# A change to a kernel

A Trainium2 kernel in raw Bass. Each change is traced through the code before it is run; then its result is given, and at the end why.

## The inputs

The reference program's inputs, by name, type and shape:

~~~text
L0_attn_x: float32 [2, 1024, 128]
L0_attn_time_decay: float32 [128]
L0_attn_time_first: float32 [128]
L0_attn_w_tk: float32 [128, 128]
L0_attn_w_tv: float32 [128, 128]
L0_attn_w_tr: float32 [128, 128]
L0_attn_w_ck: float32 [128, 512]
L0_attn_w_cv: float32 [512, 128]
L0_attn_w_cr: float32 [128, 128]
L0_attn_ln1_g: float32 [128]
L0_attn_ln1_b: float32 [128]
L0_attn_ln2_g: float32 [128]
L0_attn_ln2_b: float32 [128]
L0_attn_mix_k: float32 [1, 1, 128]
L0_attn_mix_v: float32 [1, 1, 128]
L0_attn_mix_r: float32 [1, 1, 128]
L0_attn_cmix_k: float32 [1, 1, 128]
L0_attn_cmix_r: float32 [1, 1, 128]
L0_ffn_gw1: float32 [32, 128]
L0_ffn_gb1: float32 [32]
L0_ffn_gw2: float32 [8, 32]
L0_ffn_gb2: float32 [8]
L0_ffn_qWm: float32 [128, 128]
L0_ffn_qU: float32 [8, 128, 16]
L0_ffn_qS: float32 [8, 16]
L0_ffn_qV: float32 [8, 16, 128]
L0_ffn_qb: float32 [128]
L0_ffn_kWm: float32 [128, 128]
L0_ffn_kU: float32 [8, 128, 16]
L0_ffn_kS: float32 [8, 16]
L0_ffn_kV: float32 [8, 16, 128]
L0_ffn_kb: float32 [128]
L0_ffn_vWm: float32 [128, 128]
L0_ffn_vU: float32 [8, 128, 16]
L0_ffn_vS: float32 [8, 16]
L0_ffn_vV: float32 [8, 16, 128]
L0_ffn_vb: float32 [128]
L0_ffn_oWm: float32 [128, 128]
L0_ffn_oU: float32 [8, 128, 16]
L0_ffn_oS: float32 [8, 16]
L0_ffn_oV: float32 [8, 16, 128]
L0_ffn_ob: float32 [128]
~~~

## The kernel

This version passes the check below. Parts that the changes do not touch are left out, as marked.

~~~python
import concourse.bass as bass
from concourse import mybir
from contextlib import ExitStack
B, T, C = 2, 1024, 128
P = 128
TILES = B * T // P
CHUNK = 512
CHUNKS = B * T // CHUNK
HEADS, HD = 16, 8
# ... lines 10 to 18 stand in the diff
OPENING = A_PLACES + 2 * LEAD_UNITS
OPENING_TURN = 36
TURN_STEP = 5
# ... lines 22 to 28 stand in the diff
FILL_JOBS.update({38: [("mixed", 6)], 40: [("mixed", 7)], 42: [("mixed", 8)]})
# ... lines 30 to 35 left out
EARLY = P - 2 * HD
SETS = 4
QUARTERS, QT = 4, 256
GAP = 26
STEPS = PAIRS * KEY_TILES
PRODUCT_STEP = {"mean": 26, "var": 28, "cr": 35, "ck0": 36, "ck1": 37, "ck2": 38, "ck3": 39, "cv": 42}
# ... lines 42 to 44 left out
SCALE = float(HD) ** -0.5
COLS = ["ln1_g", "ln1_b", "ln2_g", "ln2_b", "mix_k", "mix_v", "mix_r", "cmix_k", "cmix_r",
        "decay", "first", "qb", "kb", "qS", "kS", "vS", "oS"]
MATS = ["qW", "kW", "vW", "oW", "qV", "kV", "vV", "oV", "qU", "kU", "vU", "oU",
# ... lines 49 to 55 stand in the diff
        def sb(name, shape, dt=F32):
            return ctx.enter_context(nc.sbuf_tensor(name, shape, dt))
        def sem(name):
            return ctx.enter_context(nc.semaphore(name))
        col_sb = sb("col_sb", [P, len(COLS)])
        mat_sb = sb("mat_sb", [P, len(MATS), P])
# ... lines 62 to 68 left out
        kept_v = sb("kept_v", [P, CHUNKS, CHUNK])
        kept_gate = sb("kept_gate", [P, CHUNKS, CHUNK])
        xn_tok = sb("xn_tok", [P, TILES, C])
        xnT = sb("xnT", [P, B, T])
# ... lines 73 to 79 stand in the diff
        rstd = sb("rstd", [P, TILES])
# ... lines 81 to 84 left out
        qb_s = sb("qb_s", [P, 1])
# ... lines 86 to 96 left out
        sg = sb("sg", [P, 4, B])
# ... lines 98 to 120 stand in the diff
            i = COLS.index(name)
            return col_sb[:, i:i + 1]
        def mat(name):
            return mat_sb[:, MATS.index(name), :]
# ... lines 125 to 133 left out
        late_part = sem("late_part")
        late_split = sem("late_split")
        h2_carried = sem("h2_carried")
# ... lines 137 to 143 stand in the diff
        pv_done = sem("pv_done")
# ... lines 145 to 150 left out
        zeros_ok = sem("zeros_ok")
# ... lines 152 to 154 left out
        keys_set = sem("keys_set")
# ... lines 156 to 159 left out
        max_part = sem("max_part")
        shift_diff = sem("shift_diff")
# ... lines 162 to 168 stand in the diff
        pp_less_k = sem("pp_less_k")
        weights_ready = sem("weights_ready")
        ev_ready = sem("ev_ready")
        den_ready = sem("den_ready")
        y_terms = sem("y_terms")
        log_den = sem("log_den")
        log_both = sem("log_both")
        acc_ready = sem("acc_ready")
        num_ready = sem("num_ready")
        rec_ready = sem("rec_ready")
        ry_ready = sem("ry_ready")
        x1_ready = sem("x1_ready")
# ... lines 181 to 226 left out
        recip_ready = sem("recip_ready")
        neg_ident_ok = sem("neg_ident_ok")
        rows_cleared = sem("rows_cleared")
        row_of_set = sem("row_of_set")
        rows_ps = sem("rows_ps")
        q_rows_kept = sem("q_rows_kept")
        k_rows_kept = sem("k_rows_kept")
# ... lines 234 to 248 left out
        left_ps = [sem(f"left_ps{j}") for j in range(CHUNKS)]
# ... lines 250 to 256 stand in the diff
        attn_in = [sem(f"attn_in{b}") for b in range(B)]
        k_all, v_all, gate_all = ([t[:, n, :] for n in range(CHUNKS)] for t in (kept_k, kept_v, kept_gate))
        k_of, v_of, gate_of = (t[:, :, :].rearrange("p (b h) t -> p b (h t)", b=B)
                               for t in (kept_k, kept_v, kept_gate))
        xn_spare = xn_tok[:, :, :].rearrange("p (n k) c -> p n (k c)", n=CHUNKS)
        of_hT = hT[:, :, :].rearrange("p b t -> p (b t)")
        (w2, ln_s, den, ecr) = (xn_spare[:, n, :].rearrange("p (b t) -> p b t", b=B) for n in range(CHUNKS))
# ... lines 264 to 278 stand in the diff
        ctx_out_T = [xnT[:, n // 2, CHUNK * (n % 2):CHUNK * (n % 2 + 1)] for n in range(CHUNKS)]
        mix_slot += [RT[:, n // 2, CHUNK * (n % 2):CHUNK * (n % 2 + 1)] for n in range(CHUNKS)]
# ... lines 281 to 286 stand in the diff
            return ctx_sb[:, 1, 2 * P * i:2 * P * (i + 1)].rearrange("c (k p) -> c k p", p=P)
# ... lines 288 to 307 left out
        def jobs_at(step):
            here = [(name, q) for q in range(QUARTERS) for name, t in PRODUCT_STEP.items() if q * GAP + t == step]
# ... lines 310 to 313 left out
        for step in range(STEPS):
# ... lines 315 to 329 left out
        def released(at):
# ... lines 331 to 334 left out
                        "cv": (gated, q + 1), "mixed": (kvr_read, q + 1), "values": (v_read, q + 1), "out": (final_ready, q + 1)}
# ... lines 336 to 341 stand in the diff
            for p in range(PAIRS):
# ... lines 343 to 346 left out
        def _(sp):
            def head_parts(p, e, t):
                head, b = (2 * p + e) % HEADS, 2 * p // HEADS
# ... lines 350 to 370 stand in the diff
                             V[:, bass.ds(p, 1), :, :].rearrange("p o k (e d) -> p (o k e) d", e=2)
                             ).then_inc(v_in[s % 2], 16)
            def store_ctx(p, s):
                sp.wait_ge(ctx_copied, p + 2)
                sp.dma_start(ctx_dram[bass.ds(p, 1), :, :].rearrange("o r t -> (o r) t"), ctx_sb[:, s % 2, :]
                             ).then_inc(ctx_out[s % 2], 16)
            xv = x.rearrange("b (n p k) c -> (b n) p k c", p=P, k=CHUNK // P)
            for n in (0, 2):
                sp.dma_start(x_sb[:, 4 * n:4 * n + 4, :], xv[n]).then_inc(x_in[n], 16)
# ... lines 380 to 398 stand in the diff
                    sp.dma_start(w_last[g:g + HD, h, :], w_eff[EARLY + HD * e:EARLY + HD * (e + 1), 3, 1, :]
                                 ).then_inc(last_in, 16)
            def load_contexts(b, heads):
                for s in range(2):
                    sp.wait_ge(ctx_out[s], 16 * ((b * (PAIRS // 2) + heads // 2 + 1 - s) // 2) + 1)
# ... lines 404 to 422 stand in the diff
                if step != 1:
                    return
                if p + 3 < PAIRS:
                    if p + 3 == PAIRS // 2:
                        sp.wait_ge(late_split, CHUNKS)
                    sp.wait_ge(b_ready, p * 16 + 1)
                    load_pair(p + 3, (p + 3) % SETS, heads=(0,))
                if p + 1 < PAIRS:
                    if p + 1 == PAIRS // 2:
# ... lines 432 to 438 stand in the diff
            program(one_step)
            ov = out.rearrange("b (n p k) c -> (b n) p k c", p=P, k=CHUNK // P)
            for n in range(2):
                sp.wait_ge(final_ready, n + 1)
                sp.dma_start(ov[n], x_sb[:, 4 * n:4 * n + 4, :]).then_inc(out_done, 16)
            for i in range(2):
                sp.wait_ge(final_ready, 2 + 2 * i + 1)
# ... lines 446 to 448 left out
        def _(pool):
# ... lines 450 to 456 left out
            g.memset(neg_ident[:, :], 0.0).then_inc(consts, 1)
            g.memset(mean_w[:, :], 1.0 / C).then_inc(mean_w_ok, 1)
# ... lines 459 to 476 stand in the diff
            g.memset(v_op[:, :, :, :, HD:HD + 1], 1.0).then_inc(v_set, 1)
            for b in range(B):
                of_b = slice(TILES // B * b, TILES // B * (b + 1))
                pool.wait_ge(moments_ready, TILES // B * (b + 1))
                pool.wait_ge(rstd_sq, b + 1)
                g.tensor_tensor(rstd2[:, of_b], rstd2[:, of_b], moments[:, of_b, 1], ALU.mult
                                ).then_inc(var2_ready, 1)
# ... lines 484 to 489 stand in the diff
                    "p (k o) -> p k o", o=1).to_broadcast([P, CHUNK // P, C]), ALU.mult).then_inc(h_tok_ready, 1)
# ... lines 491 to 493 left out
            pool.wait_ge(x_transposed, CHUNKS)
# ... lines 495 to 498 left out
            def mix_tokens(u):
                n = CHUNK_ORDER[u]
                for m in range(3 * u, 3 * u + 3):
                    pool.wait_ge(h_scaled, m + 1)
                    g.tensor_tensor(mix_slot[m], mix_slot[m], shifted(n, 1), ALU.add).then_inc(h_mixed, 1)
            def bias_v(n):
                here = V[:, 8 * (n // 2):8 * (n // 2) + 8, 4 * (n % 2):4 * (n % 2) + 4, :]
                pool.wait_ge(v_read, n + 1)
                g.tensor_tensor(here, here, vb_ob[:, 0:1, :].rearrange("p o (r w) -> p r o w", w=2 * HD).to_broadcast(
# ... lines 508 to 535 stand in the diff
                if t == 1:
                    if q == 2:
                        pool.wait_ge(kvr_read, 3 * CHUNKS)
                        pool.wait_ge(gate_ready, CHUNKS)
                    if q > 0:
                        pool.wait_ge(acc_ready, 2 * q)
                        pool.wait_ge(x1_ready, q)
# ... lines 543 to 558 stand in the diff
                    g.tensor_tensor(d3[:, :, :], d3[:, :, :], ln_s[:, :, :], ALU.add).then_inc(pp_less_k, 1)
                    pool.wait_ge(pp_less_k, q + 1)
                    clip(lo_u, -FAR, 0.0)
                    clip(hi_u, 0.0, FAR)
                if t == 14:
                    clip(lo_y, -FAR, col("first"))
# ... lines 565 to 590 stand in the diff
                if t == 31:
# ... lines 592 to 594 left out
                    g.tensor_tensor(h2_ends[:, :, 0], h2_ends[:, :, QT], zero_c[:, 0:1].to_broadcast([P, B]),
                                    ALU.add).then_inc(h2_carried, 1)
# ... lines 597 to 655 left out
        def _(act):
# ... lines 657 to 692 left out
            a.activation(gexp[:, :], logits[:, :], ACT.Exp, bias=neg_top[:, 0:1]).then_inc(gexp_ready, 1)
            act.wait_ge(var2_ready, B)
            a.activation(rstd2[:, :], rstd2[:, :], ACT.Ln, bias=eps_c[:, 0:1]).then_inc(log_var2, 1)
# ... lines 696 to 698 left out
            a.activation(mat("qW"), mat("qW"), ACT.Copy, scale=SCALE).then_inc(q_scaled, 1)
# ... lines 700 to 726 stand in the diff
                a.activation(hT[:, n // 2, 1 + CHUNK * (n % 2):1 + CHUNK * (n % 2 + 1)], bank(h_bank(u)), ACT.Identity,
                             bias=col("ln1_b"), scale=col("ln1_g")).then_inc(h_ready, 1)
            def keep_v(n, src):
                act.wait_ge(v_ps, n + 1)
                here = V[:, 8 * (n // 2):8 * (n // 2) + 8, 4 * (n % 2):4 * (n % 2) + 4, :]
# ... lines 732 to 771 left out
            keep_kvr(5, bank(kvr_bank(5)))
            keep_gate(0)
            keep_gate(1)
            for j in range(CHUNKS):
# ... lines 776 to 783 stand in the diff
            def branch(t, q):
                if t in (5, 6):
                    d, w = ((d1, w1), (d2, w2))[t - 5]
                    act.wait_ge(exponents, q * 3 + t - 4)
                    a.activation(w[:, :, :], d[:, :, :], ACT.Exp, bias=col("decay")).then_inc(decays_ready, 1)
# ... lines 789 to 791 left out
                if 14 <= t < 18:
                    weight, sign, bias = weights[t - 14]
# ... lines 794 to 827 left out
            def exps(p, step):
                for h in range(2):
                    act.wait_ge(b_ready, p * 16 + 2 * step + h + 1)
                    a.activation(probs[:, (2 * step + h) % 4, :, :], banks[:, 2 * h:2 * h + 2, :],
# ... lines 832 to 837 stand in the diff
                now = p * KEY_TILES + step
# ... lines 839 to 864 left out
                              x_sb[:, 12 + 2 * i:14 + 2 * i, :]).then_inc(out_done, 16)
# ... lines 866 to 872 stand in the diff
                                    ALU.subtract, ALU.mult).then_inc(xn_ready, 1)
# ... lines 874 to 928 left out
            def add_main(i):
                dve.wait_ge(weff_ps, i + 1)
                at, half = WEFF_AT[i]
                v.tensor_tensor(w_eff[:, i, :, :], bank(at)[:, B * P * half:B * P * (half + 1)].rearrange(
                    "p (b o) -> p b o", b=B), mat("qkvo"[i] + "W").rearrange("p (u o) -> p u o", u=1).to_broadcast(
                    [P, B, P]), ALU.add).then_inc(weff_ready, 1)
# ... lines 935 to 939 left out
# ... lines 940 to 975 stand in the diff
                                    ).then_inc(centred2, 1)
                if t == PRODUCT_STEP["cv"]:
                    dve.wait_ge(cr_ready, q + 1)
                    dve.wait_ge(cv_ps, q + 1)
                    v.tensor_tensor(flat(gx), ring_bank(ring.index(("job", "cv", q))), flat(ecr), ALU.mult
                                    ).then_inc(gated, 1)
# ... lines 982 to 996 stand in the diff
                dve.wait_ge(final_ps, n + 1)
                here = x_sb[:, 4 * n:4 * n + 4, :].rearrange("p k c -> p (k c)")
                v.tensor_tensor(here, here, src, ALU.add).then_inc(final_ready, 1)
            def read_place(at):
# ... lines 1001 to 1005 left out
# ... lines 1006 to 1012 stand in the diff
# ... lines 1013 to 1030 left out
            for i in range(2):
                for n in (2, 3):
                    dve.wait_ge(final_ps, 2 + 2 * i + n - 1)
                    here = x_sb[:, 4 * n + 2 * i:4 * n + 2 * i + 2, :].rearrange("p k c -> p (k c)")
                    v.tensor_tensor(here, here, out_bank(n, i)[:, 0:2 * P], ALU.add).then_inc(final_ready, 1)
        @block.tensor
        def _(pe):
            mm = nc.tensor.matmul
# ... lines 1039 to 1045 stand in the diff
                last.then_inc(x_transposed, 1)
            for n in range(CHUNKS):
# ... lines 1048 to 1054 left out
            for h in range(CHUNKS // B):
                last = mm(banks[0:GATE_H, 4, 0:B], gw1_sb[:, :], of_b[:, h, :], start=(h == 0), stop=(h == 1))
# ... lines 1057 to 1071 left out
            def project(j):
                t, n = part_bank(j, 0)
                mm(bank(j), w_eff[:, t, 0, :], columns_of(xnT, n), start=True, stop=True).then_inc(left_ps[j], 1)
# ... lines 1075 to 1081 stand in the diff
            expert_weights(1)
# ... lines 1083 to 1088 left out
            take_part(0, 0)
# ... lines 1090 to 1102 stand in the diff
                    pe.wait_ge(q_rows_kept if fill_bank(name) < 2 else k_rows_kept, 2)
# ... lines 1104 to 1110 left out
            def turn_h(u):
# ... lines 1112 to 1114 left out
                for k in range(CHUNK // P):
                    last = nc.tensor.transpose(token_tiles(bank(h_bank(u)))[:, k, :], h_tok[:, 4 * n + k, :], ident[:, :])
                last.then_inc(h_transposed, 1)
            def values_of(n, dst):
                pe.wait_ge(weff_ready, 3)
                for k in range(CHUNK // P):
                    at = CHUNK * (n % 2) + P * k
                    last = mm(dst[:, P * k:P * k + P], xnT[:, n // 2, at:at + P], w_eff[:, 2, n // 2, :],
                              start=True, stop=True)
                last.then_inc(v_ps, 1)
            def mix_product(m, dst):
                pe.wait_ge(rest_in, 16)
                pe.wait_ge(h_mixed, m + 1)
                mm(dst, mat("t" + "kvr"[m % 3]), mix_slot[m], start=True, stop=True).then_inc(kvr_ps, 1)
            def project_late(j):
                t, n = part_bank(j, 1)
# ... lines 1131 to 1148 stand in the diff
                if at >= 3:
                    pe.wait_ge(*released(at - 3))
                e, c, h = place_of(k)
                if n == 0 and k == 0:
# ... lines 1153 to 1167 stand in the diff
                    pe.wait_ge(late_read, CHUNKS)
# ... lines 1169 to 1190 left out
            def project_ctx(n, dst, tiles=range(CHUNK // P)):
                rows = P if n < 2 else EARLY
# ... lines 1193 to 1198 left out
            def product(at):
# ... lines 1200 to 1223 left out
                elif name == "cv":
                    for i in range(4):
                        pe.wait_ge(kk_ready, q * 4 + i + 1)
                        last = columns(mat(f"cv{i}"), flat(kk[i]), start=(i == 0), stop=(i == 3))
                    last.then_inc(cv_ps, 1)
                else:
                    pe.wait_ge(mixed, q * 2 + 2)
                    columns(mat(name), flat(mix_in[1])).then_inc(ck_ps, 1)
# ... lines 1232 to 1243 stand in the diff
                    pe.wait_ge(turn_read, 1)
                pe.wait_ge(b_read, p * 16 + 2 * step + 2)
                for e in range(2):
                    for h in range(2):
                        g = 32 * (2 * e + h)
                        last = mm(banks[g:g + 32, PV_BANK, :], v_op[:, s % 2, step, e, :],
                                  probs[:, (2 * step + h) % 4, e, :], start=(step == 0), stop=True,
                                  skip_group_check=True)
                last.then_inc(pv_done, 1)
            def one_step(p, step):
                s, (ahead, behind, jobs) = p % SETS, step_ring[p * KEY_TILES + step]
# ... lines 1255 to 1261 stand in the diff
                for at in behind:
# ... lines 1263 to 1314 left out
    col_of.update(decay=arr(a + "time_decay"), first=arr(a + "time_first"), qb=arr(f + "qb"), kb=arr(f + "kb"))
# ... lines 1316 to 1343 left out
~~~

## The check

Each version is built for the chip and then run in the instruction-level simulator with its race detector on. The run must end, and the outputs must be finite and agree with the reference within bounds. A version can fail by a data race, a semaphore race, a deadlock, NaN or inf, wrong values, a read of memory that it has not written, or a refusal by the build. The simulator fills memory that was never written with NaN and refuses most reads of bytes that still belong to an earlier tile.

## Change 1, to the kernel above

~~~diff
--- before.py
+++ after.py
@@ -10,9 +10,9 @@
 EXPERTS, RANK, GATE_H = 8, 16, 32
 PAIRS = B * HEADS // 2
 KEY_TILES = T // P
-PARTS = 3
+PARTS = 2
 HALF = 64
-MAX_ROW = 32
+MAX_ROW = PARTS * PARTS * HD
 UNITS = 16
 LEAD_UNITS = 7
 A_PLACES = 2 * UNITS
@@ -22,7 +22,6 @@
 PV_BANK, A_BANK = 4, 5
 WEFF_AT = ((5, 0), (6, 0), (7, 0), (7, 1))
 CHUNK_ORDER = (0, 2, 1, 3)
-K_PARTS = (3, 3, 2)
 FILL_JOBS = {2: [("turn", 0), ("turn", 1)], 5: [("turn", 2), ("turn", 3)], 9: [("values", 0)], 12: [("values", 1)]}
 FILL_JOBS.update({15 + 2 * m: [("mixed", m)] for m in range(6)})
 FILL_JOBS.update({26: [("late", 0)], 28: [("late", 1)], 30: [("late", 2)], 31: [("late", 3)]})
@@ -49,7 +48,7 @@
         "tk", "tv", "tr", "cr", "ck0", "ck1", "ck2", "ck3", "cv0", "cv1", "cv2", "cv3"]
 MOE = 12
 def build(nc, x, cols, mats, rows, gw1, gb1, gw2, gb2, out):
-    F32, BF16 = mybir.dt.float32, mybir.dt.bfloat16
+    F32, F32R = mybir.dt.float32, mybir.dt.float32r
     ALU, ACT, AX = mybir.AluOpType, mybir.ActivationFunctionType, mybir.AxisListType
     ctx = ExitStack()
     with ctx:
@@ -73,7 +72,7 @@
         hT = sb("hT", [P, B, 1 + T])
         RT = sb("RT", [P, B, T])
         ident = sb("ident", [P, P])
-        neg_ident = sb("neg_ident", [P, P], BF16)
+        neg_ident = sb("neg_ident", [P, P])
         mean_w = sb("mean_w", [P, P])
         stats = sb("stats", [P, TILES, 6])
         moments = sb("moments", [P, TILES, 2])
@@ -98,23 +97,18 @@
         u_s = sb("u_s", [P, 4, B, P])
         w_eff = sb("w_eff", [P, 4, B, P])
         work = sb("work", [P, 2, CHUNKS, CHUNK])
-        parts = sb("parts", [P, 2, PARTS, CHUNKS, CHUNK], BF16)
-        ctx_T, den_T = (parts[:, t, 0:2, :, :].rearrange("p i n t -> p (i n t)").bitcast(F32).rearrange(
-            "p (n t) -> p n t", t=CHUNK) for t in range(2))
+        parts = sb("parts", [P, 2, PARTS, CHUNKS, CHUNK])
+        ctx_T, den_T = ([t[:, n, :] for n in range(CHUNKS)] for t in (kept_v, kept_gate))
         V = sb("V", [P, PAIRS, KEY_TILES, 2 * HD])
-        q_main = sb("q_main", [P, SETS, T], BF16)
-        k_main = sb("k_main", [P, SETS, T], BF16)
-        q_tail = sb("q_tail", [P, 2, T], BF16)
-        k_tail = sb("k_tail", [P, 2, T], BF16)
-        quarter_in = sb("quarter_in", [P, CHUNKS, CHUNK])
+        q_main = sb("q_main", [P, SETS, T])
+        k_main = sb("k_main", [P, SETS, T])
+        ones_rows = sb("ones_rows", [P, 1])
         v_op = sb("v_op", [P, 2, KEY_TILES, 2, 32])
         probs = sb("probs", [P, 4, 2, CHUNK])
         half_max = sb("half_max", [P, 2, KEY_TILES * 2 * 2])
         max_left = sb("max_left", [P, 2, KEY_TILES * 2])
-        max_op = sb("max_op", [P, 2, PARTS, 32], BF16)
-        w_last = sb("w_last", [P, 2, P])
-        max_rows = sb("max_rows", [32 * PARTS, 2, P], BF16)
-        ctx_sb = sb("ctx_sb", [P, 2, CHUNK])
+        max_op = sb("max_op", [P, 2, PARTS, 32])
+        max_rows = sb("max_rows", [32 * PARTS, 2, P])
         ctx_dram = nc.dram_tensor("ctx_dram", [PAIRS, P, CHUNK], F32).ap()
         banks = ctx.enter_context(nc.psum_tensor("banks", [P, 8, CHUNK], F32))
         def col(name):
@@ -137,7 +131,6 @@
         ctx_copied = sem("ctx_copied")
         moe_in = sem("moe_in")
         rest_in = sem("rest_in")
-        cleared = sem("cleared")
         v_ready = sem("v_ready")
         v_set = sem("v_set")
         b_ready = sem("b_ready")
@@ -162,7 +155,6 @@
         scaled_diff = sem("scaled_diff")
         mixed = sem("mixed")
         carried = sem("carried")
-        windows = sem("windows")
         run_max_ready = sem("run_max_ready")
         exponents = sem("exponents")
         log_sum = sem("log_sum")
@@ -250,7 +242,7 @@
         part_ready = [sem(f"part_ready{j}") for j in range(CHUNKS)]
         x_in = [sem(f"x_in{n}") for n in range(CHUNKS)]
         main_in = [[sem(f"main_in{s}{e}") for e in range(2)] for s in range(SETS)]
-        tail_in = [sem(f"tail_in{s}") for s in range(2)]
+        ones_in = sem("ones_in")
         v_in = [sem(f"v_in{s}") for s in range(2)]
         max_in = [sem(f"max_in{s}") for s in range(2)]
         ctx_out = [sem(f"ctx_out{s}") for s in range(2)]
@@ -264,15 +256,16 @@
         (d1, d2, d3, w1) = (work[:, 1, n, :].rearrange("p (b t) -> p b t", b=B) for n in range(CHUNKS))
         kk = [work[:, 0, n, :].rearrange("p (b t) -> p b t", b=B) for n in range(CHUNKS)]
         (x1, xc2, sq2) = (of_hT[:, CHUNK * n:CHUNK * (n + 1)].rearrange("p (b t) -> p b t", b=B) for n in range(3))
-        (k_q, v_q, gate_q, x_q) = (quarter_in[:, n, :].rearrange("p (b t) -> p b t", b=B) for n in range(CHUNKS))
         last_r, last_T = work[:, 1, 0, :], work[:, 1, 1, :]
-        lo_u, hi_u, lo_y, hi_y, ev, num, rec = d1, d2, w1, w2, k_q, ln_s, den
+        lo_u, hi_u, lo_y, hi_y, num, rec = d1, d2, w1, w2, ln_s, den
         rs2, dh, gx = sq2, sq2, ecr
         mix_in = [xc2, dh]
         of_u = u_s[:, :, :, :].rearrange("p i b o -> p (i b o)")
+        ctx_sb = of_u.rearrange("p (s t) -> p s t", s=2)
+        w_last = mat_sb[:, 8:10, :]
         of_mats = mat_sb[:, 0:8, :].rearrange("p m c -> p (m c)")
         late = [of_u[:, 0:CHUNK], of_u[:, CHUNK:], of_mats[:, 0:CHUNK], of_mats[:, CHUNK:]]
-        row_of = quarter_in[0:2 * HD, 0, 0:PARTS * P].bitcast(BF16).rearrange("r (t i m) -> r t i m", t=2, i=PARTS)
+        row_of = q_main[:, SETS - 1, 0:CHUNK].rearrange("r (t i m) -> r t i m", t=2, i=PARTS)
         h_tok = work[:, 0, :, :].rearrange("p n (k c) -> p (n k) c", c=C)
         h_shift = [xn_spare[:, n, :] for n in range(CHUNKS)]
         mix_slot = [work[:, 1, n, :] for n in range(CHUNKS)]
@@ -281,6 +274,8 @@
         mix_slot += [work[:, 0, n, :] for n in range(CHUNKS)]
         run = sb("run", [P, 4, B, QT + 1])
         run_max, run_sum, run_acc, h2 = (run[:, i, :, :] for i in range(4))
+        def exact(t):
+            return t.bitcast(F32R)
         def bank(i):
             return banks[:, i, :]
         def last_columns(i):
@@ -336,6 +331,8 @@
             return taken_by[name] if name in taken_by else (relu_ready, q * 4 + int(name[2:]) + 1)
         def out_bank(n, i):
             return bank(2) if (n, i) == (3, 1) else ring_bank(len(ring) + 2 * (n - 2) + i)
+        def quarter(t, q):
+            return t[:, :, QT * q:QT * (q + 1)]
         def quarters_at(step):
             return [(step - q * GAP, q) for q in reversed(range(QUARTERS)) if step >= q * GAP]
         def program(one_step):
@@ -350,21 +347,15 @@
                 return parts[HD * head:HD * head + HD, t, :, 2 * b:2 * b + 2, :].rearrange("d i n t -> d i (n t)")
             def load_pair(p, s, heads=(0, 1)):
                 for e in heads:
-                    for i, used in enumerate(K_PARTS):
-                        here = slice(HALF * e + PARTS * HD * i, HALF * e + PARTS * HD * i + used * HD)
-                        sp.dma_start(q_main[here, s, :], head_parts(p, e, 0)[:, i:i + 1, :].to_broadcast([HD, used, T])
+                    for i in range(PARTS):
+                        here = slice(HALF * e + PARTS * HD * i, HALF * e + PARTS * HD * (i + 1))
+                        sp.dma_start(q_main[here, s, :], head_parts(p, e, 0)[:, i:i + 1, :].to_broadcast([HD, PARTS, T])
                                      ).then_inc(main_in[s][e], 16)
-                        sp.dma_start(k_main[here, s, :], head_parts(p, e, 1)[:, 0:used, :]
-                                     ).then_inc(main_in[s][e], 16)
-            def load_tails(p, s):
-                for e in range(2):
-                    last = slice(HALF * e, HALF * e + HD)
-                    sp.dma_start(q_tail[last, s, :], head_parts(p, e, 0)[:, 2, :]).then_inc(tail_in[s], 16)
-                    sp.dma_start(k_tail[last, s, :], head_parts(p, e, 1)[:, 2, :]).then_inc(tail_in[s], 16)
+                        sp.dma_start(k_main[here, s, :], head_parts(p, e, 1)).then_inc(main_in[s][e], 16)
             def place_max(p, s, some=range(PARTS)):
                 sp.wait_ge(turn_read, p + 1)
                 for i in some:
-                    sp.dma_start(q_tail[MAX_ROW + i:MAX_ROW + i + HALF + 1:HALF, s % 2, :],
+                    sp.dma_start(q_main[MAX_ROW + i:MAX_ROW + i + HALF + 1:HALF, s, :],
                                  max_rows[32 * i + 16:32 * i + 32, s % 2, :]).then_inc(max_in[s % 2], 16)
             def stage_v(p, s):
                 sp.dma_start(v_op[:, s % 2, :, :, :].rearrange("p k e w -> p (k e) w")[:, :, 0:HD],
@@ -380,19 +371,21 @@
             sp.wait_ge(x_in[2], 16)
             sp.dma_start(mat_sb[:, 0:MOE, :], mats[:, 0:MOE, :]).then_inc(moe_in, 16)
             sp.dma_start(mat_sb[:, MOE:, :], mats[:, MOE:, :]).then_inc(rest_in, 16)
-            sp.wait_ge(cleared, 1)
-            sp.wait_ge(keys_set, 1)
             for j in range(CHUNKS):
                 sp.wait_ge(part_ready[j], PARTS)
-            load_tails(0, 0)
             load_pair(1, 1)
+            sp.wait_ge(k_rows_kept, 2)
+            for e in range(2):
+                here = slice(HALF * e + MAX_ROW, HALF * e + MAX_ROW + PARTS)
+                sp.dma_start(k_main[here, 1:, :], k_main[here, 0:1, :].to_broadcast([PARTS, SETS - 1, T])
+                             ).then_inc(ones_in, 16)
             load_pair(2, 2)
             sp.wait_ge(v_ready, 2)
             sp.wait_ge(v_set, 2)
             stage_v(0, 0)
-            place_max(0, 0, range(2))
+            place_max(0, 0, range(1))
             sp.wait_ge(weff_ready, 4)
-            sp.wait_ge(zeros_ok, 1)
+            sp.wait_ge(zeros_ok, 2)
             for e in range(2):
                 for h in range(2):
                     g = 32 * (2 * e + h)
@@ -404,19 +397,17 @@
                 for hs in range(2):
                     at = (b * (HEADS // 2) * 4 + hs) * 32 * CHUNK
                     head_step = 2 * 32 * CHUNK
-                    sp.dma_start(den_T[0:HD * heads, 2 * b + hs, :], bass.AP(
+                    sp.dma_start(den_T[2 * b + hs][0:HD * heads, :], bass.AP(
                         ctx_dram.tensor, at + HD * CHUNK, [[head_step, heads], [0, HD], [1, CHUNK]])
                     ).then_inc(attn_in[b], 16)
-                    sp.dma_start(ctx_T[0:HD * heads, 2 * b + hs, :], bass.AP(
+                    sp.dma_start(ctx_T[2 * b + hs][0:HD * heads, :], bass.AP(
                         ctx_dram.tensor, at, [[head_step, heads], [CHUNK, HD], [1, CHUNK]])
                     ).then_inc(attn_in[b], 16)
             def one_step(p, step):
                 if step == 0 and p > 0:
                     store_ctx(p - 1, (p - 1) % SETS)
                 if step == 0 and p == PAIRS - 2:
-                    for s in range(SETS):
-                        for e in range(2):
-                            sp.wait_ge(main_in[s][e], (PAIRS // SETS - (s == 0)) * 96)
+                    sp.wait_ge(x1_ready, QUARTERS)
                     load_contexts(0, HEADS)
                 if step == 0 and p == PAIRS - 1:
                     load_contexts(1, HEADS - 2)
@@ -432,7 +423,6 @@
                         sp.wait_ge(v_ready, CHUNKS)
                     sp.wait_ge(pv_done, p * 8 + 1)
                     stage_v(p + 1, (p + 1) % SETS)
-                    load_tails(p + 1, (p + 1) % 2)
                     place_max(p + 1, (p + 1) % SETS)
                 if p + 3 < PAIRS:
                     load_pair(p + 3, (p + 3) % SETS, heads=(1,))
@@ -459,18 +449,21 @@
             pool.wait_ge(consts, 3)
             g.affine_select(out=lower[:, :, :], in_=lower[:, :, :], compare_op=ALU.is_gt, fill=0.0, base=0,
                             pattern=[[1, EXPERTS], [-1, EXPERTS]], channel_multiplier=0).then_inc(lower_ok, 1)
-            g.affine_select(out=neg_ident[:, :], in_=neg_ident[:, :], compare_op=ALU.not_equal, fill=-1.0, base=0,
+            g.affine_select(out=exact(neg_ident[:, :]), in_=neg_ident[:, :], compare_op=ALU.not_equal, fill=-1.0, base=0,
                             pattern=[[-1, P]], channel_multiplier=1).then_inc(neg_ident_ok, 1)
             g.memset(zero_c[:, :], 0.0)
-            g.memset(w_last[:, :, :], 0.0)
             g.memset(max_op[:, :, :, :], 0.0).then_inc(zeros_ok, 1)
             g.memset(hT[:, :, 0:1], 0.0)
             g.memset(run[:, 0, :, QT:QT + 1], NEG_INF)
             g.memset(run[:, 1, :, QT:QT + 1], 1.0)
             g.memset(run[:, 2:4, :, QT:QT + 1], 0.0).then_inc(run_set, 1)
             for s in range(2):
-                g.memset(ctx_sb[:, s, 0:1], 0.0).then_inc(ctx_out[s], 1)
-            g.memset(q_tail[:, :, :], 0.0).then_inc(cleared, 1)
+                pool.nop().then_inc(ctx_out[s], 1)
+            g.memset(ones_rows[:, :], 0.0).then_inc(keys_set, 1)
+            pool.wait_ge(keys_set, 1)
+            for e in range(2):
+                g.memset(ones_rows[HALF * e + MAX_ROW:HALF * e + MAX_ROW + PARTS, :], 1.0).then_inc(keys_set, 1)
+            pool.wait_ge(keys_set, 3)
             g.memset(row_of[:, :, :, :], 0.0).then_inc(rows_cleared, 1)
             g.memset(v_op[:, :, :, :, :], 0.0).then_inc(v_set, 1)
             pool.wait_ge(v_set, 1)
@@ -484,6 +477,7 @@
             pool.wait_ge(rstd2_ready, B)
             pool.wait_ge(xn_ready, TILES)
             pool.wait_ge(us_ready, 8)
+            g.memset(w_last[:, :, :], 0.0).then_inc(zeros_ok, 1)
             for n in CHUNK_ORDER:
                 of_n = slice(4 * n, 4 * n + 4)
                 g.tensor_tensor(h_tok[:, of_n, :], xn_tok[:, of_n, :], rstd2[:, of_n].rearrange(
@@ -508,28 +502,20 @@
                     [P, 8, 4, 2 * HD]), ALU.add).then_inc(v_ready, 1)
             def split_late(j):
                 t, n = part_bank(j, 1)
-                m0, m1, m2 = (parts[:, t, i, n, :] for i in range(PARTS))
+                m0, m1 = (parts[:, t, i, n, :] for i in range(PARTS))
                 pool.wait_ge(late_read, j + 1)
-                g.tensor_copy(m0, late[j]).then_inc(late_part, 1)
-                pool.wait_ge(late_part, 3 * j + 1)
-                g.tensor_tensor(late[j], late[j], m0, ALU.subtract).then_inc(late_part, 1)
-                pool.wait_ge(late_part, 3 * j + 2)
-                g.tensor_copy(m1, late[j]).then_inc(late_part, 1)
-                pool.wait_ge(late_part, 3 * j + 3)
-                g.tensor_tensor(m2, late[j], m1, ALU.subtract).then_inc(late_split, 1)
+                g.tensor_copy(exact(m0), late[j]).then_inc(late_part, 1)
+                pool.wait_ge(late_part, j + 1)
+                g.tensor_tensor(exact(m1), late[j], m0, ALU.subtract).then_inc(late_split, 1)
             def split_max(p, s):
                 left = max_left[:, s % 2, :]
-                m0, m1, m2 = (max_op[:, s % 2, i, 16:32] for i in range(PARTS))
+                m0, m1 = (max_op[:, s % 2, i, 16:32] for i in range(PARTS))
                 pool.wait_ge(half_combined, p + 1)
                 if p >= 2:
                     pool.wait_ge(turn_ps, p - 1)
-                g.tensor_copy(m0, left).then_inc(max_part, 1)
-                pool.wait_ge(max_part, p * 4 + 1)
-                g.tensor_tensor(left, left, m0, ALU.subtract).then_inc(max_part, 1)
-                pool.wait_ge(max_part, p * 4 + 2)
-                g.tensor_copy(m1, left).then_inc(max_part, 1)
-                pool.wait_ge(max_part, p * 4 + 3)
-                g.tensor_tensor(m2, left, m1, ALU.subtract).then_inc(max_part, 1)
+                g.tensor_copy(exact(m0), left).then_inc(max_part, 1)
+                pool.wait_ge(max_part, p * 2 + 1)
+                g.tensor_tensor(exact(m1), left, m0, ALU.subtract).then_inc(max_part, 1)
             def clip(out_, low, high):
                 g.tensor_scalar(out_[:, :, :], d3[:, :, :], high, low, ALU.min, ALU.max).then_inc(clipped, 1)
             def branch(t, q):
@@ -543,16 +529,14 @@
                     ends = run[:, 0:3, :, :].rearrange("p i b t -> p (i b) t")
                     g.tensor_tensor(ends[:, :, 0], ends[:, :, QT], zero_c[:, 0:1].to_broadcast([P, 3 * B]),
                                     ALU.add).then_inc(carried, 1)
-                    for window, whole in ((k_q, k_of), (gate_q, gate_of), (v_q, v_of), (x_q, xnT[:, :, :])):
-                        g.tensor_copy(window[:, :, :], whole[:, :, bass.ds(q * QT, QT)]).then_inc(windows, 1)
                 before, after = run_max[:, :, 0:QT], run_max[:, :, 1:]
                 if t == 4:
                     pool.wait_ge(run_max_ready, q * 2 + 2)
-                    pool.wait_ge(windows, q * 4 + 1)
+                    pool.wait_ge(carried, q + 1)
                     g.tensor_tensor(d1[:, :, :], before, after, ALU.subtract).then_inc(exponents, 1)
-                    g.tensor_tensor(d2[:, :, :], k_q[:, :, :], after, ALU.subtract).then_inc(exponents, 1)
+                    g.tensor_tensor(d2[:, :, :], quarter(k_of, q), after, ALU.subtract).then_inc(exponents, 1)
                 if t == 7:
-                    g.tensor_tensor(d3[:, :, :], before, k_q[:, :, :], ALU.subtract).then_inc(exponents, 1)
+                    g.tensor_tensor(d3[:, :, :], before, quarter(k_of, q), ALU.subtract).then_inc(exponents, 1)
                 if t == 13:
                     pool.wait_ge(exponents, q * 3 + 3)
                     pool.wait_ge(log_sum, q + 1)
@@ -565,26 +549,25 @@
                     clip(hi_y, col("first"), FAR)
                 if t == 16:
                     pool.wait_ge(weights_ready, q * 4 + 2)
-                    pool.wait_ge(windows, q * 4 + 4)
-                    g.tensor_tensor(ev[:, :, :], hi_u[:, :, :], v_q[:, :, :], ALU.mult).then_inc(ev_ready, 1)
+                    g.tensor_tensor(quarter(k_of, q), hi_u[:, :, :], quarter(v_of, q), ALU.mult).then_inc(ev_ready, 1)
                 if t == 18:
                     pool.wait_ge(weights_ready, q * 4 + 4)
                     g.tensor_tensor(den[:, :, :], lo_y[:, :, :], hi_y[:, :, :], ALU.add).then_inc(den_ready, 1)
-                    g.tensor_tensor(num[:, :, :], hi_y[:, :, :], v_q[:, :, :], ALU.mult).then_inc(y_terms, 1)
+                    g.tensor_tensor(num[:, :, :], hi_y[:, :, :], quarter(v_of, q), ALU.mult).then_inc(y_terms, 1)
                 if t == 19:
                     pool.wait_ge(acc_ready, q * 2 + 2)
-                    g.tensor_tensor(ev[:, :, :], lo_y[:, :, :], run_acc[:, :, 0:QT], ALU.mult).then_inc(y_terms, 1)
+                    g.tensor_tensor(quarter(k_of, q), lo_y[:, :, :], run_acc[:, :, 0:QT], ALU.mult).then_inc(y_terms, 1)
                     pool.wait_ge(y_terms, q * 2 + 2)
-                    g.tensor_tensor(num[:, :, :], num[:, :, :], ev[:, :, :], ALU.add).then_inc(num_ready, 1)
+                    g.tensor_tensor(num[:, :, :], num[:, :, :], quarter(k_of, q), ALU.add).then_inc(num_ready, 1)
                 if t == 20:
                     pool.wait_ge(log_den, q + 1)
-                    g.tensor_tensor(den[:, :, :], den[:, :, :], gate_q[:, :, :], ALU.add).then_inc(log_both, 1)
+                    g.tensor_tensor(den[:, :, :], den[:, :, :], quarter(gate_of, q), ALU.add).then_inc(log_both, 1)
                 if t == 22:
                     pool.wait_ge(num_ready, q + 1)
                     pool.wait_ge(rec_ready, q + 1)
                     g.tensor_tensor(num[:, :, :], num[:, :, :], rec[:, :, :], ALU.mult).then_inc(ry_ready, 1)
                     pool.wait_ge(ry_ready, q + 1)
-                    g.tensor_tensor(x1[:, :, :], num[:, :, :], x_q[:, :, :], ALU.add).then_inc(x1_ready, 1)
+                    g.tensor_tensor(x1[:, :, :], num[:, :, :], quarter(xnT, q), ALU.add).then_inc(x1_ready, 1)
                 if t == PRODUCT_STEP["mean"] + 1:
                     pool.wait_ge(centred2, q + 1)
                     g.tensor_tensor(sq2[:, :, :], xc2[:, :, :], xc2[:, :, :], ALU.mult).then_inc(squared2, 1)
@@ -700,27 +683,28 @@
             act.wait_ge(rows_cleared, 1)
             act.wait_ge(ident_ok, 1)
             for e in range(2):
-                of_head = ident[0:2 * HD, HD * e:HD * e + HD]
-                for i, used in enumerate(K_PARTS):
+                of_head = ident[:, HD * e:HD * e + HD]
+                for i in range(PARTS):
                     at = HALF * e + PARTS * HD * i
-                    a.copy(row_of[:, 0, i, at:at + used * HD].rearrange("r (d j) -> r d j", j=used),
-                           of_head.rearrange("r (d o) -> r d o", o=1).to_broadcast([2 * HD, HD, used])
+                    a.copy(exact(row_of[:, 0, i, at:at + PARTS * HD]).rearrange("r (d j) -> r d j", j=PARTS),
+                           of_head.rearrange("r (d o) -> r d o", o=1).to_broadcast([P, HD, PARTS])
                            ).then_inc(row_of_set, 1)
-                    for j in range(used):
-                        a.copy(row_of[:, 1, j, at + j:at + used * HD:used], of_head).then_inc(row_of_set, 1)
+                    for j in range(PARTS):
+                        a.copy(exact(row_of[:, 1, j, at + j:at + PARTS * HD:PARTS]), of_head).then_inc(row_of_set, 1)
             act.wait_ge(qb_ready, 2)
             def part(j, b, i):
                 t, n = part_bank(j, b)
                 act.wait_ge(left_ps[j], PARTS * b + i + 1)
-                a.activation(parts[:, t, i, n, :], bank(j), ACT.Identity,
+                a.activation(exact(parts[:, t, i, n, :]), bank(j), ACT.Identity,
                              bias=col("kb") if t else qb_s[:, 0:1]).then_inc(part_ready[j], 1)
             for i in range(PARTS):
                 for j in (0, 2):
                     part(j, 0, i)
             act.wait_ge(rows_ps, 1)
-            a.copy(q_main[:, 0, 0:CHUNK], bank(0)).then_inc(q_rows_kept, 1)
+            a.copy(exact(q_main[:, 0, 0:CHUNK]), bank(0)).then_inc(q_rows_kept, 1)
             act.wait_ge(rows_ps, 3)
-            a.copy(k_main[:, 0, CHUNK:], bank(3)).then_inc(k_rows_kept, 1)
+            act.wait_ge(keys_set, 3)
+            a.activation(exact(k_main[:, 0, CHUNK:]), bank(3), ACT.Identity, bias=ones_rows[:, 0:1]).then_inc(k_rows_kept, 1)
             def keep_h(u):
                 n = CHUNK_ORDER[u]
                 act.wait_ge(h_transposed, u + 1)
@@ -776,8 +760,8 @@
                 keep_late(j)
             copy_turned(0)
             act.wait_ge(turn_read, 1)
-            act.dma_start(q_tail[MAX_ROW + 2:MAX_ROW + 2 + HALF + 1:HALF, 0, :],
-                          max_rows[80:96, 0, :]).then_inc(max_in[0], 16)
+            act.dma_start(q_main[MAX_ROW + 1:MAX_ROW + 1 + HALF + 1:HALF, 0, :],
+                          max_rows[48:64, 0, :]).then_inc(max_in[0], 16)
             for m in range(6, 9):
                 keep_kvr(m, bank(kvr_bank(m)))
             weights = ((lo_u, 1.0, 0.0), (hi_u, -1.0, 0.0), (lo_y, 1.0, neg_first[:, :]), (hi_y, -1.0, col("first")))
@@ -832,6 +816,8 @@
                                  ACT.Exp).then_inc(b_read, 1)
             def copy_ctx(p, s, before):
                 act.wait_ge(pv_done, (p + 1) * 8)
+                if p == 0:
+                    act.wait_ge(late_split, 2)
                 act.wait_ge(ctx_out[s % 2], before * 16 + 1)
                 a.copy(ctx_sb[:, s % 2, :], bank(PV_BANK)).then_inc(ctx_copied, 1)
             def one_step(p, step):
@@ -866,7 +852,6 @@
         @block.vector
         def _(dve):
             v = nc.vector
-            v.memset(k_tail[:, :, :], 1.0).then_inc(keys_set, 1)
             def normalise(n):
                 for i in range(4 * n, 4 * n + 4):
                     v.tensor_scalar(xn_tok[:, i, :], x_sb[:, i, :], moments[:, i, 0:1], rstd[:, i:i + 1],
@@ -940,36 +925,34 @@
             def part(j, b, i):
                 t, n = part_bank(j, b)
                 dve.wait_ge(left_ps[j], PARTS * b + i + 1)
-                v.tensor_scalar(parts[:, t, i, n, :], bank(j), col("kb") if t else qb_s[:, 0:1], None, ALU.add
+                v.tensor_scalar(exact(parts[:, t, i, n, :]), bank(j), col("kb") if t else qb_s[:, 0:1], None, ALU.add
                                 ).then_inc(part_ready[j], 1)
             dve.wait_ge(qb_ready, 2)
             part(1, 0, 0)
             part(3, 0, 0)
             part(1, 0, 1)
+            part(3, 0, 1)
             dve.wait_ge(weff_ps, 4)
             add_main(2)
             add_main(3)
-            part(3, 0, 1)
-            part(1, 0, 2)
-            part(3, 0, 2)
             dve.wait_ge(rows_ps, 2)
-            v.tensor_copy(k_main[:, 0, 0:CHUNK], bank(2)).then_inc(k_rows_kept, 1)
+            dve.wait_ge(keys_set, 3)
+            v.tensor_scalar(exact(k_main[:, 0, 0:CHUNK]), bank(2), ones_rows[:, 0:1], None, ALU.add).then_inc(k_rows_kept, 1)
             dve.wait_ge(rows_ps, 4)
-            v.tensor_copy(q_main[:, 0, CHUNK:], bank(1)).then_inc(q_rows_kept, 1)
+            v.tensor_copy(exact(q_main[:, 0, CHUNK:]), bank(1)).then_inc(q_rows_kept, 1)
             def scan(b, out_, c0, data1, op0, op1, done):
                 v.tensor_tensor_scan(out_[:, b, 1:], c0[:, b, :], data1, out_[:, b, 0:1], op0, op1).then_inc(done, 1)
             def branch(t, q):
                 if t in (2, 3):
                     dve.wait_ge(carried, q + 1)
-                    dve.wait_ge(windows, q * 4 + 1)
-                    scan(t - 2, run_max, k_q, col("decay").to_broadcast([P, QT]), ALU.max, ALU.add, run_max_ready)
+                    scan(t - 2, run_max, quarter(k_of, q), col("decay").to_broadcast([P, QT]), ALU.max, ALU.add, run_max_ready)
                 if t in (9, 10):
                     dve.wait_ge(decays_ready, q * 2 + 2)
                     scan(t - 9, run_sum, w1, w2[:, t - 9, :], ALU.mult, ALU.add, sum_ready)
                 if t == 16:
                     dve.wait_ge(ev_ready, q + 1)
                     for b in range(B):
-                        scan(b, run_acc, lo_u, ev[:, b, :], ALU.mult, ALU.add, acc_ready)
+                        scan(b, run_acc, lo_u, quarter(k_of, q)[:, b, :], ALU.mult, ALU.add, acc_ready)
                 if t == PRODUCT_STEP["mean"]:
                     dve.wait_ge(mean2_ps, q + 1)
                     v.tensor_tensor(flat(xc2), flat(x1), ring_bank(ring.index(("job", "mean", q))), ALU.subtract
@@ -982,15 +965,15 @@
             def normalise_ctx(n):
                 rows = P if n < 2 else EARLY
                 if n == 0:
-                    dve.wait_ge(windows, QUARTERS * 4)
+                    dve.wait_ge(x1_ready, QUARTERS)
                     dve.wait_ge(v_ready, CHUNKS)
                     dve.wait_ge(late_split, CHUNKS)
                 dve.wait_ge(attn_in[n // 2], 64)
-                v.reciprocal(den_T[0:rows, n, :], den_T[0:rows, n, :]).then_inc(recip_ready, 1)
+                v.reciprocal(den_T[n][0:rows, :], den_T[n][0:rows, :]).then_inc(recip_ready, 1)
                 dve.wait_ge(recip_ready, n + 1)
                 v.tensor_tensor(ctx_out_T[n][0:rows, :].rearrange("c (k p) -> c p k", k=CHUNK // P),
-                                ctx_T[0:rows, n, :].rearrange("c (p k) -> c p k", k=CHUNK // P),
-                                den_T[0:rows, n, :].rearrange("c (p k) -> c p k", k=CHUNK // P), ALU.mult
+                                ctx_T[n][0:rows, :].rearrange("c (p k) -> c p k", k=CHUNK // P),
+                                den_T[n][0:rows, :].rearrange("c (p k) -> c p k", k=CHUNK // P), ALU.mult
                                 ).then_inc(attn_ready, 1)
             def add_out(n, src):
                 dve.wait_ge(xob_ready, n + 1)
@@ -1006,7 +989,7 @@
                 if k == A_PLACES - 1:
                     dve.wait_ge(*released(at))
                     if n >= 2:
-                        dve.wait_ge(max_part, 4 * (n - 1))
+                        dve.wait_ge(max_part, 2 * (n - 1))
                     v.tensor_reduce(max_left[:, n % 2, :], half_max[:, n % 2, :].rearrange("p (c h) -> p c h", h=2),
                                     axis=AX.X, op=ALU.max).then_inc(half_combined, 1)
             for at in range(OPENING):
@@ -1039,7 +1022,7 @@
             pe.wait_ge(ident_ok, 1)
             def warm(times):
                 for _ in range(times):
-                    mm(bank(7)[:, 0:P], neg_ident[:, :], neg_ident[:, :], start=True, stop=True)
+                    mm(bank(7)[:, 0:P], exact(neg_ident[:, :]), exact(neg_ident[:, :]), start=True, stop=True)
             def turn_x(n):
                 for k in range(CHUNK // P):
                     last = nc.tensor.transpose(token_tiles(bank(n))[:, k, :], xn_tok[:, 4 * n + k, :], ident[:, :])
@@ -1075,7 +1058,7 @@
             def take_part(j, i):
                 t, n = part_bank(j, 0)
                 pe.wait_ge(part_ready[j], i + 1)
-                mm(bank(j), neg_ident[:, :], parts[:, t, i, n, :], start=False, stop=True,
+                mm(bank(j), exact(neg_ident[:, :]), exact(parts[:, t, i, n, :]), start=False, stop=True,
                    skip_group_check=True).then_inc(left_ps[j], 1)
             pe.wait_ge(moe_in, 16)
             expert_weights(0)
@@ -1090,13 +1073,9 @@
             project(3)
             take_part(1, 0)
             take_part(2, 0)
+            take_part(3, 0)
             expert_weights(2)
             expert_weights(3)
-            take_part(0, 1)
-            take_part(3, 0)
-            take_part(1, 1)
-            take_part(2, 1)
-            take_part(3, 1)
             def bank_free(name):
                 u = fill_order.index(name)
                 if fill_bank(name) < 4:
@@ -1131,18 +1110,17 @@
                 bank_free(f"late{j}")
                 mm(bank(fill_bank(f"late{j}")), w_eff[:, t, 1, :], columns_of(xnT, n), start=True, stop=True
                    ).then_inc(late_ps, 1)
-            pe.wait_ge(row_of_set, 22)
+            pe.wait_ge(row_of_set, 12)
             def pair_rows(j):
                 t, n = part_bank(j, 0)
                 pe.wait_ge(part_ready[j], PARTS)
                 for i in range(PARTS):
-                    last = mm(bank(j), row_of[:, t, i, :], parts[0:2 * HD, t, i, n, :], start=(i == 0),
+                    last = mm(bank(j), exact(row_of[:, t, i, :]), exact(parts[:, t, i, n, :]), start=(i == 0),
                               stop=(i == PARTS - 1))
                 last.then_inc(rows_ps, 1)
             for j in (0, 2, 3, 1):
                 pair_rows(j)
             pe.wait_ge(weff_ready, 4)
-            pe.wait_ge(keys_set, 1)
             def fill_place(at):
                 _, n, k = ring[at]
                 s, dst = n % SETS, ring_bank(at)
@@ -1153,15 +1131,14 @@
                     pe.wait_ge(q_rows_kept, 2)
                     pe.wait_ge(k_rows_kept, 2)
                 elif n > 0 and k < 2:
-                    pe.wait_ge(main_in[s][e], (n // SETS + (s > 0)) * 96)
-                mm(dst, q_main[HALF * e:HALF * (e + 1), s, P * c:P * c + P],
-                   k_main[HALF * e:HALF * (e + 1), s, CHUNK * h:CHUNK * h + CHUNK],
+                    pe.wait_ge(main_in[s][e], (n // SETS + (s > 0)) * 64)
+                mm(dst, exact(q_main[HALF * e:HALF * e + MAX_ROW, s, P * c:P * c + P]),
+                   exact(k_main[HALF * e:HALF * e + MAX_ROW, s, CHUNK * h:CHUNK * h + CHUNK]),
                    start=True, stop=True).then_inc(a_ready, 1)
             def turn_max(p):
-                pe.wait_ge(max_part, p * 4 + 4)
-                for i in range(PARTS):
-                    last = mm(banks[32 * i:32 * i + 32, PV_BANK, 0:P], max_op[:, p % 2, i, :], neg_ident[:, :],
-                              start=(p == 0), stop=True, skip_group_check=True)
+                pe.wait_ge(max_part, p * 2 + 2)
+                last = mm(banks[0:32 * PARTS, PV_BANK, 0:P], exact(max_op[:, p % 2, :, :].rearrange("c i r -> c (i r)")),
+                          exact(neg_ident[:, :]), start=(p == 0), stop=True, skip_group_check=True)
                 last.then_inc(turn_ps, 1)
             def between(at):
                 if at == OPENING_TURN:
@@ -1232,12 +1209,10 @@
             def scores(p, s, step, h):
                 if p > 0 or step > 0:
                     pe.wait_ge(b_read, p * 16 + 2 * step + h - 1)
-                for q_rows, k_rows, used in ((q_main, k_main, HALF), (q_tail, k_tail, MAX_ROW + PARTS)):
-                    for e in range(2):
-                        at = s if q_rows is q_main else s % 2
-                        last = mm(bank(2 * h + e), k_rows[HALF * e:HALF * e + used, at, P * step:P * step + P],
-                                  q_rows[HALF * e:HALF * e + used, at, CHUNK * h:CHUNK * h + CHUNK],
-                                  start=(q_rows is q_main), stop=(q_rows is q_tail))
+                for e in range(2):
+                    here = slice(HALF * e, HALF * e + MAX_ROW + PARTS)
+                    last = mm(bank(2 * h + e), exact(k_main[here, s, P * step:P * step + P]),
+                              exact(q_main[here, s, CHUNK * h:CHUNK * h + CHUNK]), start=True, stop=True)
                 last.then_inc(b_ready, 1)
             def values(p, s, step):
                 if p == 0 and step == 0:
@@ -1255,7 +1230,8 @@
                 for at in ahead:
                     fill_place(at)
                 if step == 0:
-                    pe.wait_ge(tail_in[p % 2], (p // 2 + 1) * 64)
+                    if p == 1:
+                        pe.wait_ge(ones_in, 32)
                     pe.wait_ge(max_in[p % 2], (p // 2 + 1) * 16 * PARTS)
                 scores(p, s, step, 0)
                 scores(p, s, step, 1)
~~~

### Trace

**1. Inventory, in diff order.**
- Constants: PARTS 3→2, MAX_ROW = 2·2·8 = 32, K_PARTS removed.
- Dtypes: `neg_ident`, `parts`, `q_main`, `k_main`, `max_op`, `max_rows` go BF16→F32, the matmul operands among them read through `exact` (F32R).
- Removed: `q_tail`, `k_tail`, `quarter_in`, `tail_in`, `cleared`, `windows`. New: `ones_rows`, `ones_in`.
- Aliases: `ctx_T`/`den_T` on `kept_v`/`kept_gate`; `ctx_sb` on `u_s`; `w_last` on `mat_sb[:, 8:10]`; `row_of` on `q_main` set 3; ev on `k_of`.
- SP: load_pair, place_max, ones broadcast, `zeros_ok` 2, `x1_ready` wait.
- Pool: ones memsets, nop increments, late `w_last` memset, two-part splits, direct quarter reads.
- ACT and DVE: `exact` outputs, `ones_rows` bias, `late_split` wait in `copy_ctx`, part order, scans.
- PE: fewer `take_part`, `row_of_set` 12, K = 32 and K = 34 matmuls, one `turn_max` matmul.

**2. Space.** The changes in bytes per partition are: neg_ident +256, parts +8192, q/k_main +16384, tails −8192, quarter_in −8192, ones +4, max_op +128, w_last −1024, max_rows +512, ctx_sb −4096. The net is +3972. The known large buffers sum to about 208,900 bytes against about 212,800 usable. The small buffers are partly left out, so the total cannot be formed. The visible ones are tens to hundreds of bytes each, so an overflow is possible but not shown.

**3. Row layout.** For head e and part i, `at = 64e + 16i`. The q row is `at + 2d + j` = q part i, and the k row is k part j from `at + j : at + 16 : 2`. This gives the four products in rows 0–31. The DMA forms `to_broadcast([HD, PARTS, T])` and `head_parts(p, e, 1)` give the same order of 16 rows. `row_of_set`: 2 heads × 2 parts × (1+2) = 12, matching `wait_ge(row_of_set, 12)`. `row_of` now has K = 128. The memset clears every row and `ident[:, HD*e:...]` selects only rows 8e..8e+7, so the other heads contribute zero.

**4. main_in.** Each head issues 2 × 2 DMAs, 64 counts. Pair 1 set 1 waits (0+1)·64, pair 4 set 0 waits (1+0)·64, pair 15 set 3 waits (3+1)·64. Set 0 skips its first load, so the counts match.

**5. Does row_of meet a load of set 3?** The first write of set 3 is `load_pair(3, 3, heads=(0,))` after `b_ready` 1. `pair_rows` precedes scores on PE, and matmuls complete in program order, so its reads are over.

**6. Ones rows.** Pool clears `ones_rows`, waits `keys_set` 1, writes 1.0 to rows 32–33 and 96–97, reaching 3. ACT and DVE both wait for 3 before adding it as bias, so k rows 32, 33, 96, 97 of set 0 are 0 + 1. SP waits `k_rows_kept` 2, then copies these rows to sets 1–3: 2 DMAs, `ones_in` 32, awaited at p == 1 before scores. `load_pair` writes only rows 0–31 and 64–95, so the broadcast is disjoint from loads, and later pairs keep it.

**7. Max rows.** `q_rows_kept` writes all partitions of set 0, including row 32. Can it land after `place_max(0)`? `place_max` waits `turn_read` 1, which follows `turn_ps`, `max_part`, `half_combined` and `a_ready`, and fill_place waited `q_rows_kept` 2. Ordered. Pair 0 has one SP DMA plus the ACT DMA of `max_rows[48:64]`: 32 counts, equal to 1·16·2. Pair 1 has two SP DMAs. Pair 15 on slot 1 waits 8·32 = 256, and eight odd pairs give that. For reuse, set (p+1)%4 was last read by scores of pair p−3, finished before `pv_done` p·8+1.

**8. turn_max in PV_BANK.** The output is now 64 partitions, two whole quadrants, and max_op places its values in columns 16:32 of each part. With start False for p > 0 it adds zeros to PV rows 0–15, while PV adds zeros to rows 16–31 because v_op columns beyond 8 are zero. The Trainium skill's PSUM page makes the start flag clear only the bank and quadrants written; here that happens only at p = 0, before values, which wait `turn_read` 1. The body of `copy_turned` is left out.

**9. Splits.** `max_part` rises 2 per pair: the DVE wait for n = 2 is 2, for n = 15 is 28, exactly pair n−2's end. `turn_max` waits 2p+2. `late_part` rises once per j and its wait is j+1.

**10. Opening parts.** PE runs project, `take_part(j, 0)`, giving `left_ps[j]` 2. ACT and DVE part i waits i+1. DVE now finishes part(3,0,1) before `weff_ps` 4. Does this deadlock? PE issues `take_part(3, 0)` before expert_weights(2) and (3), needing only part(3,0,0), so no cycle. `pair_rows` overwrites the bank after `part_ready` 2, when both parts have been read.

**11. ctx_sb on u_s.** Slot 0 is late[0] and slot 1 late[1]. `copy_ctx` at p = 0 waits `late_split` 2, after both splits; p = 1 inherits this. The nop gives `ctx_out` its +1, and no DMA can increment before the first copy waited for ≥ 1. Nothing needs the removed memset's data.

**12. w_last.** Columns 8 and 9 are qU and kU. The memset follows `us_ready` 8, when all eight scaled U copies exist. The loads follow `zeros_ok` 2, and `late` occupies only mats 0–7.

**13. Direct quarter reads.** Removing the windows copies leaves `carried` q+1 for DVE. Pool issues it after `kvr_read` 12 and `gate_ready` 4 at q = 2. The q = 0 waits are in left-out lines. In t = 16, `quarter(k_of, q)` is overwritten: the scan is closed by `run_max_ready` and d2/d3 by `exponents` q·3+3. At t = 19 it is overwritten again after `acc_ready` 2q+2, so both scans have read it. Quarters do not overlap.

**14. ctx_T on kept_v.** SP waits `x1_ready` 4 before load_contexts(0). For q = 3, x1 comes at step 78+22 = 100, and pair 14 starts at 112. The v reads are closed by `ev_ready`/`acc_ready` and `y_terms`, the gate read by `log_both` feeding `rec_ready`. The xnT read is x1's own, and `normalise_ctx` waits 4 before writing xnT.

**15. Row tiles and operands.** Scores read K = 34 at partitions 0 and 64 into banks 2h and 2h+1, so the two row tiles never share a bank. Every F32R matmul has both operands through `exact`. Compute writes of non-constant data are marked `exact`; constant memsets and DMA copies of rounded data are plain. Zero and one survive rounding, and the DMAs move F32 to F32 with no cast. Whether the builder demands a marked producer is not stated, and the Trainium skill does not say. Two parts with all four products keep close to full precision.

**16. Weighing.** No counted wait, alias or layout fails. The riskiest new access is the context load over `kept_v`/`kept_gate`, closed by `sp.wait_ge(x1_ready, QUARTERS)`, next to the ctx_sb overlay closed by `act.wait_ge(late_split, 2)`. What remains is a build refusal over space or F32R producers. The forecast is a pass.

Verdict before the run: it passes the check (chance of passing: 77 in 100).

### Result

The version passed the check. It also gave the right result on a Trainium2 chip.

## Why change 1 passed

A near version failed with a data race:

~~~text
RaceCondition: Serialization hazard (Pool instruction with Q7 core 0 writing SBUF partitions 32-47 then Pool instruction with Q7 core 2 writing SBUF partitions 32-47): the earlier instruction is Pool instruction #21 and engine Pool is only synchronized with Pool instructions through #20 when the current instruction issues; two Q7 cores both reading, or both writing, the same 16 SBUF partitions at the same time can corrupt data and hang the Pool engine (seen on trn2 hardware). Make the Pool engine wait for the earlier instruction's completion before it issues the current one.
Earlier instruction:
[cut]
~~~

From that version to this one:

~~~diff
--- before.py
+++ after.py
@@ -464,4 +464,5 @@
             for e in range(2):
                 g.memset(ones_rows[HALF * e + MAX_ROW:HALF * e + MAX_ROW + PARTS, :], 1.0).then_inc(keys_set, 1)
+            pool.wait_ge(keys_set, 3)
             g.memset(row_of[:, :, :, :], 0.0).then_inc(rows_cleared, 1)
             g.memset(v_op[:, :, :, :, :], 0.0).then_inc(v_set, 1)
~~~

The easiest place to break is the new Pool sequence on `ones_rows`. `g.memset(ones_rows[HALF * e + MAX_ROW:HALF * e + MAX_ROW + PARTS, :], 1.0)` starts at partition 32 for e = 0, so Q7 core 0 serves partitions 32-47. The next different Pool write, `g.memset(row_of[:, :, :, :], 0.0)`, now spans all 128 partitions from start 0, so core 2 serves 32-47. Its old alias covered only `0:2 * HD`, partitions 0-15.

The deciding rule comes from the message: two Q7 cores must not write the same 16 partitions at once. The GPSIMD page adds that consecutive Pool instructions are no barrier between cores. `pool.wait_ge(keys_set, 3)` keeps the order: one increment from the clear plus two from the small memsets means both have completed.

The near version lacks exactly that line. Its message names core 0 then core 2 on 32-47, with synchronization only through #20. The one added line only makes Pool wait for the two small memsets before the `row_of` memset, so #20 is the clear covered by `pool.wait_ge(keys_set, 1)`, #21 the e = 0 memset, and the later instruction the `row_of` memset. That first wait also closes the opposite handoff, core 2 then core 0. The two small memsets use core 0 on 32-47 and on 96-111, so they do not collide.

The trace in hindsight. The forecast was right, but its reasons missed the nearest danger. Step 6 traced `keys_set` to 3 and credited ACT and DVE only; it never tested Pool's own `pool.wait_ge(keys_set, 3)` or the core change between memsets. Step 16 ranked the context load riskiest, though the near run shows the Pool wait was load-bearing.

One statement in step 8 is too wide: clearing "only at p = 0" holds for `turn_max` alone, since `values` has `start=(step == 0)` and clears its quadrants of PV_BANK at the first step of every pair. Recounted: +3972 bytes, 12 for `row_of_set`, 64 to 256 for `main_in`, 256 for `max_in`, 2 to 28 for `max_part`, step 100 against 112. The result settles the doubts on space and on F32R producers. Steps 8, 12 and 13 lean partly on left-out lines: the `copy_turned` body, the `us_ready` increments and the q = 0 waits.

To carry over. When a change adds a Pool instruction whose operand starts at a nonzero partition, map its cores from that start and check for a completion wait on both sides before Pool instructions that reach the same 16 partitions through another core.
